# A change to a kernel

A Trainium2 kernel in raw Bass. Each change is traced through the code before it is run; then its result is given, and at the end why.

## The inputs

From the reference program:

~~~python
kernel_name = 'mk_gnn_resnorm_d1_gnn_r8_5acdc9'
~~~

The reference program's inputs, by name, type and shape:

~~~text
x: float32 [12500, 256]
src: int32 [200000]
dst: int32 [200000]
L0_gnn_Wk: float32 [256, 256]
L0_gnn_bk: float32 [256]
L0_gnn_Wq: float32 [256, 256]
L0_gnn_bq: float32 [256]
L0_gnn_Wv: float32 [256, 256]
L0_gnn_bv: float32 [256]
L0_gnn_Wa: float32 [256, 256]
L0_gnn_ba: float32 [256]
L0_gnn_rel_att: float32 [8, 32, 32]
L0_gnn_rel_msg: float32 [8, 32, 32]
L0_gnn_rel_pri: float32 [8]
L0_gnn_skip: float32 []
~~~

## The kernel

This version passes the check below. Parts that the changes do not touch are left out, as marked.

~~~python
from contextlib import ExitStack
import math
import concourse.bass as bass
from concourse import mybir
ALU = mybir.AluOpType
ACT = mybir.ActivationFunctionType
AX = mybir.AxisListType
F32 = mybir.dt.float32
BF16 = mybir.dt.bfloat16
I32 = mybir.dt.int32
P = 128
G = 15
C = P * G
R3 = 3
BIG = 1e30
EPS = 1e-5
PAIRS = [(g, min(2, G - g)) for g in range(0, G, 2)]
NQ = len(PAIRS)
FOURS = [(g, min(4, G - g)) for g in range(0, G, 4)]
NT = len(FOURS)
PRE = 5
class Tile2:
    def __init__(self, turn, off):
        self.turn, self.off, self.par = turn, off, off % 2
    def done(self, per=1, credit=0, back=0):
        return self.turn * (2 * per) + ((self.off + 1) * per + credit - back)
    def landed(self, per=16):
        return self.turn * per + (self.off // 2 + 1) * per
    def next(self):
        return Tile2(self.turn, self.off + 1)
class Chunk:
    def __init__(self, turn, off):
        self.turn, self.off, self.slot = turn, off, off % R3
    def at(self, per=1, j=None):
        return self.turn * (R3 * per) + ((self.off + PRE) * per + (per if j is None else j))
    def landed(self, per=16, ahead=0):
        return self.turn * per + (self.off // R3 + 1 + ahead) * per
    def number(self):
        return self.turn * R3 + self.off
    def plus(self, k):
        return Chunk(self.turn, self.off + k)
def gnn_program(nc, x, src, dst, Wk, bk, Wq, bq, Wv, bv, Wa, ba, rel_att, rel_msg, rel_pri, skip, out):
    N, D = x.shape
    E = src.shape[0]
    H, DK, _ = rel_att.shape
# ... lines 46 to 52 left out
    SM = R3 * ((W + JX + 2) // R3)
# ... lines 54 to 58 left out
    EP = 2 + E + TAIL
    NPAIR = -(-N // (2 * P))
    PL = NPAIR // 2
    assert NPAIR == 2 * PL + 1
    KC = 3 * G + 2
    with ExitStack() as ctx:
        def sb(name, shape, dt=F32):
            return ctx.enter_context(nc.sbuf_tensor(name, shape, dt))
# ... lines 67 to 70 left out
        res_dram = nc.dram_tensor("res_rows", (N + P, D), F32, kind="Internal").ap()
# ... lines 72 to 75 left out
        bank = [ctx.enter_context(nc.psum_tensor(f"bank{i}", [P, 512], F32)) for i in range(8)]
        ps_q = bank[0:3]
        ps_agg = bank[3]
        ps_oh = bank[4:6]
        ps_small = bank[6]
        ps_wf = bank[7]
        TAILT = ps_small[0:H, 0:P]
# ... lines 83 to 89 stand in the diff
        SLOT = G * KP
        def on_kv(slot, first, shape, dt=F32):
            steps, run = [], 1
            for n in reversed(shape[1:]):
                steps.insert(0, [run, n])
                run *= n
            if dt == BF16:
                whole = bass.AP(kv, slot * SLOT + first, [[R3 * SLOT, shape[0]], [1, run // 2]]).bitcast(BF16)
                return whole.rearrange("p (a b c) -> p a b c", a=shape[1], b=shape[2])
            ap = bass.AP(kv, slot * SLOT + first, [[R3 * SLOT, shape[0]]] + steps)
# ... lines 100 to 116 left out
        iota_w = on_kv(1, 6500, [P, P])
        padi = on_kv(2, 0, [16, 2 * (TAIL // 16)], I32)
        xt = on_kv(2, 2700, [P, 2, 2, D])
        xT = on_kv(2, 3724, [P, 2, 512])
        kvs = on_kv(2, 4748, [P, 2, 2, 2 * D])
        res = on_kv(2, 6796, [P, 2, 2, D]) if 6796 + 1024 <= SLOT else on_kv(1, 6700, [P, 2, 2, D])
# ... lines 123 to 129 stand in the diff
        bkv = sb("bkv", [P, 2 * D])
        wq = sb("wq", [P, 2, D])
        bq_w = sb("bq_w", [P, D])
        wa = sb("wa", [P, 2, D])
        ba_w = sb("ba_w", [P, D])
        skc = sb("skc", [P, 5])
        thr = sb("thr", [P, 4])
        ones = sb("ones", [P, P])
# ... lines 138 to 153 left out
        table_b = sb("table_b", [KC, G, P], BF16)
# ... lines 155 to 160 left out
        codes = sb("codes", [P, KC], BF16)
        codesT = sb("codesT", [KC, R3, P], BF16)
        onehot = sb("onehot", [P, G, P])
# ... lines 164 to 170 left out
        mlc = sb("mlc", [P, 2, H])
        mlT = sb("mlT", [H, R3, 2 * P])
# ... lines 173 to 198 left out
        consts = sem("consts")
# ... lines 200 to 202 left out
        dve_setup = sem("dve_setup")
        fold_in = sem("fold_in")
        fold_mm = sem("fold_mm")
        fold_cp = sem("fold_cp")
# ... lines 207 to 211 left out
        x_in = [sem("x_in0"), sem("x_in1")]
# ... lines 213 to 223 left out
        res_sum = sem("res_sum")
        res_out = [sem("res_out0"), sem("res_out1")]
# ... lines 226 to 232 left out
        def event(name, per=1, first=0):
            s = sem(name)
            prefill.append((s, (first + PRE) * per))
            return s
        u_rdy = event("u_rdy")
        sq_rdy = event("sq_rdy")
        hi_rdy = event("hi_rdy")
# ... lines 240 to 246 stand in the diff
        same_rdy = event("same_rdy")
        msk_rdy = event("msk_rdy")
        run_rdy = event("run_rdy")
        one_rdy = event("one_rdy")
        mlc_rdy = event("mlc_rdy")
        mlT_cp = event("mlT_cp")
        q_edge = event("q_edge", NQ)
        q_used = event("q_used", NQ)
        tail_rdy = event("tail_rdy")
        tail_T = event("tail_T")
        across_rdy = event("across_rdy")
        carry_T = event("carry_T")
        d_rdy = event("d_rdy")
        ex_rdy = event("ex_rdy")
        w_rdy = event("w_rdy", NT)
        agg_done = event("agg_done", NT, -1)
        acc_rdy = event("acc_rdy", 1, -1)
        carry_out = event("carry_out", 16, 0)
        carry_in = event("carry_in", 32, 0)
        tn_rdy = event("tn_rdy", 1, -1)
        tn_T = event("tn_T", 1, -1)
# ... lines 268 to 274 stand in the diff
        def bc(ap, axis, n):
            shape = list(ap.shape)
            return ap.unsqueeze(axis).to_broadcast(shape[:axis] + [n] + shape[axis:])
        def flat(t):
            return t.rearrange("p h g -> p (h g)")
        def back(t, width, first, n, rows=None):
            return bass.AP(t, first, [[width, rows or t.shape[0]], [-1, n]])
        def turns(eng):
# ... lines 283 to 289 stand in the diff
        def rows1(t, base):
            return bass.AP(t.tensor, base, [[t.shape[1], P], [1, t.shape[1]]])
        STEP = 2 * P * D
        block = ctx.enter_context(nc.Block())
        @block.sync
        def _(sp):
# ... lines 296 to 309 left out
            sp.dma_start(skc[:, 0:1], bass.AP(skip.tensor, 0, [[0, P], [1, 1]])).then_inc(wts_in, 16)
# ... lines 311 to 325 left out
            sp.dma_start(rows1(res_dram, N * D), zero_rows).then_inc(zeros_in, 16)
            for k in range(2):
                sp.dma_start(bass.AP(q_dram.tensor, N * QW + k * (QW // 2), [[QW, P], [1, QW // 2]]),
                             zero_rows[:, 0:QW // 4].bitcast(BF16)).then_inc(zeros_in, 16)
            def load_tile(t, base):
                sp.wait_ge(x_T, t.done())
                sp.nop(nofuse=True)
# ... lines 333 to 355 stand in the diff
            for k in range(2):
                sp.wait_ge(q_out[k], 16 * (PL + 2 - k))
                sp.wait_ge(res_out[k], 16 * (PL + 2 - k))
            def load_chunk(c, s):
                first = sp.value_load(base_i[0:1, bass.ds(s, 1)], min_val=0, max_val=EP - C - 2)
                second = sp.snap(first + 1)
                rows = sp.value_load(query_i[0:1, bass.ds(s + 2, 1)], min_val=0, max_val=N * QW)
                sp.wait_ge(q_used, c.plus(-R3).at(NQ))
                sp.nop(nofuse=True)
                sp.dma_start(dst_l[:, c.slot], bass.AP(dst_pad.tensor, first, [[G, P], [1, G + 2]]))\
# ... lines 366 to 368 left out
                sp.wait_ge(q_edge, c.plus(-R3).at(NQ))
                sp.nop(nofuse=True)
                sp.dma_start(qs[:, c.slot].rearrange("p k d -> p (k d)"), rows1(q_dram, rows)).then_inc(q_in[c.slot], 16)
            def load_residual(c, s):
                rows = sp.value_load(res_i[0:1, bass.ds(s + 2, 1)], min_val=0, max_val=N * D)
                sp.wait_ge(yy_rdy, c.plus(-R3).at())
                sp.nop(nofuse=True)
                sp.dma_start(xr[:, c.slot], rows1(res_dram, rows)).then_inc(xr_in[c.slot], 16)
            def carry_sums(c, s):
                row = sp.value_load(row_i[0:1, bass.ds(s + 1, 1)], min_val=0, max_val=(P - 1) * WC)
                more = sp.snap(row + D)
                sp.wait_ge(acc_rdy, c.plus(-1).at())
# ... lines 381 to 409 left out
            sp.wait_ge(out_done, Chunk(n, -1).at(32))
            sp.nop(nofuse=True)
            sp.dma_start(out[N - P:N], last_dram[P:2 * P]).then_inc(last_out, 16)
            sp.wait_ge(idx_in[2], Chunk(n, 2).landed(32))
            sp.nop(nofuse=True)
            sp.wait_ge(q_in[2], Chunk(n, 2).landed())
# ... lines 416 to 418 left out
        def _(pool):
# ... lines 420 to 424 left out
            pool.memset(knots[:, 0:1], N).then_inc(pool_knots, 1)
            pool.memset(knots[:, 1:3], N - 1).then_inc(pool_knots, 1)
# ... lines 427 to 430 left out
            pool.memset(ones[:, :], 1.0).then_inc(consts, 1)
            after(pool.memset(ident[:, :], 0.0))
            pool.affine_select(out=ident[:, :], in_=ident[:, :], compare_op=ALU.not_equal, fill=1.0,
                               base=0, pattern=[[-1, P]], channel_multiplier=1).then_inc(consts, 1)
            pool.iota(thr[:, 0:1], pattern=[[0, 1]], base=0, channel_multiplier=P,
                      allow_small_or_imprecise_dtypes=True).then_inc(consts, 1)
            pool.iota(thr[:, 1:2], pattern=[[0, 1]], base=0, channel_multiplier=1,
                      allow_small_or_imprecise_dtypes=True).then_inc(consts, 1)
# ... lines 439 to 446 stand in the diff
            pool.iota(nu[:, :], pattern=[[-1, P]], base=P, channel_multiplier=0,
                      allow_small_or_imprecise_dtypes=True).then_inc(consts, 1)
            pool.iota(pickr[:, 0:1], pattern=[[0, 1]], base=0, channel_multiplier=1,
                      allow_small_or_imprecise_dtypes=True).then_inc(consts, 1)
            after(pool.memset(lower, 1.0))
            pool.affine_select(out=lower, in_=lower, compare_op=ALU.is_gt, fill=0.0,
                               base=0, pattern=[[1, P]], channel_multiplier=-1).then_inc(consts, 1)
            pool.memset(codes[:, :], 1.0).then_inc(consts, 1)
            for k in range(2):
                pool.wait_ge(kv_out[k], 16 * (PL + 2 - k))
                pool.wait_ge(q_out[k], 16 * (PL + 2 - k))
                pool.wait_ge(res_out[k], 16 * (PL + 2 - k))
# ... lines 459 to 461 left out
            def gather(c):
                pool.wait_ge(idx_in[c.slot], c.landed(32))
                pool.nop(nofuse=True)
                for t, (g0, gn) in enumerate(FOURS):
                    pool.wait_ge(agg_done, c.plus(-R3).at(NT, t + 1))
# ... lines 467 to 481 left out
        def _(pe):
# ... lines 483 to 487 left out
            for k in range(3):
                last = nc.tensor.matmul(bank[1 + k][:, 0:SM], cmp[:, k * P:(k + 1) * P], act_a, start=True, stop=True)
# ... lines 490 to 493 left out
            for k in range(4):
                for a in range(2):
# ... lines 496 to 500 left out
                    last = nc.tensor.matmul(bank[2 * k + 1][:, a * P:(a + 1) * P], bwide[:, k, a], r,
                                            start=True, stop=True)
                last.then_inc(fold_mm, 1)
            def transpose_x(t):
                pe.wait_ge(x_in[t.par], t.landed())
                pe.wait_ge(x_Tc, t.done())
                for j in range(2):
                    for kh in range(2):
                        last = nc.tensor.transpose(bank[t.par][:, (2 * j + kh) * P:(2 * j + kh + 1) * P],
                                                   xt[:, t.par, j, kh * P:(kh + 1) * P], ident[:, :])
                last.then_inc(x_T, 1)
            def project(t):
                pe.wait_ge(x_Tc, t.done(credit=2))
                pe.wait_ge(kv_add, t.done())
                pe.wait_ge(q_add, t.done())
                for j in range(2):
                    for kh in range(2):
                        last = nc.tensor.matmul(bank[2 + 2 * t.par + j][:, :],
                                                xT[:, t.par, (2 * j + kh) * P:(2 * j + kh + 1) * P],
                                                wkv[:, kh], start=(kh == 0), stop=(kh == 1))
                    for kh in range(2):
                        last = nc.tensor.matmul(bank[6 + t.par][:, j * D:(j + 1) * D],
                                                xT[:, t.par, (2 * j + kh) * P:(2 * j + kh + 1) * P],
                                                wq[:, kh], start=(kh == 0), stop=(kh == 1))
                last.then_inc(kv_mm, 1)
            pe.wait_ge(fold_cp, 4)
            transpose_x(Tile2(0, 0))
            with pe.Fori(0, PL) as i:
                for b in range(2):
                    transpose_x(Tile2(i, b).next())
                    project(Tile2(i, b))
            project(Tile2(PL, 0))
# ... lines 533 to 555 stand in the diff
                                            codesT[:, k.slot], start=True, stop=True)
                last.then_inc(ohT_mm, 1)
            def spread_q(k, q):
                g0, gn = PAIRS[q]
                if q == 0:
                    pe.wait_ge(q_in[k.slot], k.landed())
                if q % 2 == 0:
                    pe.wait_ge(ohT_cp, k.at(NT, q // 2 + 1))
                pe.wait_ge(q_used, k.at(NQ, q - 2))
                for g in range(g0, g0 + gn):
                    for part in range(3):
                        last = nc.tensor.matmul(ps_q[(k.slot * NQ + q) % 3][:, (g - g0) * D:(g - g0 + 1) * D],
                                                onehotT[:, k.slot, g], qs[:, k.slot, part],
                                                start=(part == 0), stop=(part == 2))
                last.then_inc(q_edge, 1)
            def tails_T(c):
                pe.wait_ge(tail_rdy, c.at())
                nc.tensor.transpose(TAILT, bmax[:, :, G - 1], ident[:, :])
                nc.tensor.transpose(HEADT, bmax[:, :, 0], ident[:, :]).then_inc(tail_T, 1)
            def carries_T(c):
                pe.wait_ge(across_rdy, c.at())
                pe.nop(nofuse=True)
                nc.tensor.transpose(CARRY[:, 0:H], xs[:, 0:P], ident[0:H, 0:H])
                nc.tensor.transpose(FIRST, xs[:, P:P + 1], ident[0:H, 0:H])
                nc.tensor.transpose(CARRY[:, H:2 * H], ys[:, 1:P + 1], ident[0:H, 0:H]).then_inc(carry_T, 1)
            def aggregate(c, t):
                g0, gn = FOURS[t]
                if t == 0:
                    pe.wait_ge(acc_rdy, c.plus(-1).at())
                pe.wait_ge(oh_cp, c.at(NT, t + 1))
                pe.wait_ge(w_rdy, c.at(NT, t + 1))
                for g in range(g0, g0 + gn):
# ... lines 588 to 595 stand in the diff
                    last = nc.tensor.transpose(WFA[:, kh * P:(kh + 1) * P], tn[:, kh * P:(kh + 1) * P], ident[:, :])
                last.then_inc(tn_T, 1)
            def finish_mm(p):
                pe.wait_ge(tT_cp, p.at())
                pe.wait_ge(yy_rdy, p.plus(-1).at())
                nc.tensor.matmul(WFB, tT[:, 0:P], wa[:, 0], start=True, stop=False)
                nc.tensor.matmul(WFB, tT[:, P:2 * P], wa[:, 1], start=False, stop=True).then_inc(y_mm, 1)
# ... lines 603 to 610 stand in the diff
                spread_q(Chunk(0, 1), q)
            n = turns(pe)
            with pe.Fori(0, n) as i:
                for b in range(R3):
                    c = Chunk(i, b)
# ... lines 616 to 641 stand in the diff
            act.wait_ge(wts_in, N_WTS)
            nc.scalar.activation(skc[:, 1:2], skc[:, 0:1], ACT.Exp, scale=-1.0).then_inc(skip_exp, 1)
            def copy_xT(t):
                act.wait_ge(x_T, t.done(credit=2))
                act.wait_ge(kv_mm, t.done())
                nc.scalar.activation(xT[:, t.par], bank[t.par][:, :], ACT.Copy).then_inc(x_Tc, 1)
            def store_tile(t, base):
                act.wait_ge(kv_add, t.done(credit=2))
                act.dma_start(rows2(kv_dram, base), kvs[:, t.par]).then_inc(kv_out[t.par], 16)
            def query_part(t, part):
                if part == 0:
                    act.wait_ge(q_add, t.done(credit=2))
                    act.wait_ge(q_out[t.par], t.landed())
                    nc.scalar.activation(qb[:, t.par, :, 0:D], qf[:, t.par], ACT.Copy).then_inc(q_hi, 1)
                else:
                    act.wait_ge(q_rest, t.done(credit=2))
                    nc.scalar.activation(qb[:, t.par, :, D:2 * D], qrest[:, t.par], ACT.Copy).then_inc(q_mid, 1)
# ... lines 659 to 678 stand in the diff
            store_q(t, (N - 2 * P) * QW)
            count = [0]
            K_ACT, STEPS0 = 0, 0
            def lapped(ins):
                count[0] += 1
                ins.then_inc(astep, 1)
# ... lines 685 to 687 left out
            def edge_codes(k, at):
                got = lapped(nc.scalar.activation(nbw[:, :], nbw_t[:, bass.ds(k.number(), 1)], ACT.Copy))
                act.wait_ge(idx_in[k.slot], k.landed(32))
                act.wait_ge(lo_rdy, k.plus(-1).at())
                settle(at, got)
                nc.scalar.activation(u[:, k.slot], dst_l[:, k.slot], ACT.Relu, scale=-1.0, bias=nbw[:, 0:1])\
                    .then_inc(u_rdy, 1)
                act.wait_ge(code_T, k.plus(-1).at())
                act.wait_ge(u_rdy, k.at())
                nc.scalar.activation(codes[:, 0:G], u[:, k.slot, 1:G + 1], ACT.Copy)
            def square_high(k):
                act.wait_ge(sq_rdy, k.at())
                nc.scalar.activation(codes[:, G:2 * G], sq[:, :], ACT.Copy).then_inc(hi_rdy, 1)
            def masks(k, at):
                act.wait_ge(same_rdy, k.at())
                nc.scalar.activation(msk[:, :], same[:, :], ACT.Copy, scale=BIG, bias=-BIG).then_inc(msk_rdy, 1)
                act.wait_ge(tail_rdy, k.plus(-R3).at())
                act.wait_ge(msk_rdy, k.at())
                inner = runs[:, k.slot, 0:H * G].rearrange("p (h g) -> p h g", h=H)[:, :, 1:G]
                nc.scalar.activation(inner, bc(msk[:, 1:G], 1, H), ACT.Copy)
                nc.scalar.activation(link[:, :], msk[:, 0:G + 1:G], ACT.Copy, bias=-BIG).then_inc(run_rdy, 1)
            def link_masks(k):
                act.wait_ge(one_rdy, k.at())
                nc.scalar.activation(mlc[:, :, :], bc(msk[:, 0:G + 1:G], 2, H), ACT.Identity, bias=one_run[:, 0:1])\
# ... lines 712 to 731 stand in the diff
                act.wait_ge(ohT_mm, k.at(NT, t + 1))
                if t == 0:
                    act.wait_ge(q_edge, k.plus(-R3).at(NQ))
                nc.scalar.activation(onehotT[:, k.slot, g0:g0 + gn].rearrange("p g k -> p (g k)"),
                                     ps[:, 0:gn * P], ACT.Relu).then_inc(ohT_cp, 1)
            def copy_sums(p):
                act.wait_ge(agg_done, p.at(NT))
                act.wait_ge(carry_out, p.at(16))
                act.wait_ge(tn_rdy, p.plus(-1).at())
                nc.scalar.activation(acc[:, :], ps_agg[:, 0:WC], ACT.Copy).then_inc(acc_rdy, 1)
            def weights(c):
                act.wait_ge(d_rdy, c.at())
                nc.scalar.activation(kv[:, c.slot, :, 2 * D:2 * D + H], dexp[:, :, :], ACT.Exp).then_inc(ex_rdy, 1)
            def copy_tT(p):
                act.wait_ge(tn_T, p.at())
                act.wait_ge(y_mm, p.plus(-1).at())
                nc.scalar.activation(tT[:, :], WFA, ACT.Copy).then_inc(tT_cp, 1)
            def statistics(p, at):
                cols = ln[:, p.slot]
                act.wait_ge(yy_rdy, p.at())
                act.wait_ge(fin_done, p.plus(-R3).at())
                mean = lapped(nc.scalar.activation(scratch[:, :], yy[:, p.slot], ACT.Copy, scale=-1.0 / (16 * D),
                                                   accum_out=cols[:, 0:1]))
                settle(at, mean)
                var = lapped(nc.scalar.activation(scratch[:, :], yy[:, p.slot], ACT.Square, scale=1.0 / 16,
                                                  bias=cols[:, 0:1], accum_out=cols[:, 4:5]))
                settle(at, var)
                half = lapped(nc.scalar.activation(cols[:, 1:2], cols[:, 4:5], ACT.Identity, scale=0.5,
                                                   bias=lnc[:, 0:1]))
                settle(at, half)
                nc.scalar.activation(cols[:, 2:3], cols[:, 1:2].bitcast(I32), ACT.Exp, scale=-math.log(2.0) / (1 << 24),
                                     bias=lnc[:, 1:2]).then_inc(var_rdy, 1)
            def layer_norm(p):
                act.wait_ge(norm_rdy, p.at())
                nc.scalar.activation(yy[:, p.slot], yy[:, p.slot], ACT.Identity, scale=ln[:, p.slot, 7:8],
                                     bias=ln[:, p.slot, 3:4]).then_inc(fin_done, 1)
            assert D == 256
            act.wait_ge(setup_done, 1)
            c0 = Chunk(0, 0)
            for b in range(2):
                k = Chunk(0, b)
# ... lines 773 to 780 stand in the diff
            K_ACT = 4 * R3
            n = turns(act)
            with act.Fori(0, n) as i:
                count[0] = 0
# ... lines 785 to 816 stand in the diff
            def after(ins):
                step[0] += 1
                ins.then_inc(dve_setup, 1)
                v.wait_ge(dve_setup, step[0])
            v.wait_ge(consts, N_CONST)
# ... lines 822 to 825 left out
            after(v.tensor_tensor(tcol[:, 0:1], tcol[:, 0:1], tcol[:, 8:9], ALU.mult))
# ... lines 827 to 830 left out
            v.scalar_tensor_tensor(out=tcol[:, 4:5], in0=tcol[:, 3:4], scalar=1.0, in1=tcol[:, 2:3], op0=ALU.add,
                                   op1=ALU.mult).then_inc(tab_in, 1)
# ... lines 833 to 909 left out
            for a in range(2):
                last = v.tensor_scalar(rfold[:, 2, a], ident[:, :], pcol[:, a:a + 1], 1.0 / math.sqrt(DK),
# ... lines 912 to 914 left out
            last.then_inc(fold_in, 1)
# ... lines 916 to 919 left out
            for k, (wt, off, bt) in enumerate(((wkv, 0, bkv), (wkv, D, bkv), (wq, 0, bq_w), (wa, 0, ba_w))):
                v.wait_ge(fold_mm, k + 1)
                folded = bank[2 * k][:, :].rearrange("p (a c) -> p a c", a=2)
                bias = bank[2 * k + 1][:, 0:D]
                if k == 1:
# ... lines 925 to 927 left out
                    last = v.tensor_copy(bt[:, off:off + D].rearrange("p (d h) -> p d h", h=H),
                                         bias.rearrange("p (h d) -> p d h", h=H))
                elif k == 0:
                    after(v.tensor_copy(wt[:, :, off:off + D], folded))
                    last = v.tensor_copy(bt[:, off:off + D], bias)
                elif k == 2:
                    after(v.tensor_copy(wt[:, :, :], folded))
                    last = v.tensor_copy(bt[:, :], bias)
                else:
                    after(v.tensor_scalar(wt[:, :, :], folded, skc[:, 3:4], None, ALU.mult))
# ... lines 938 to 943 stand in the diff
                                bc(bq_w[:, :], 1, 2), ALU.add).then_inc(q_add, 1)
                v.wait_ge(kv_out[t.par], t.landed())
                for j in range(2):
                    last = v.tensor_tensor(kvs[:, t.par, j], bank[2 + 2 * t.par + j][:, :], bkv[:, :], ALU.add)
                last.then_inc(kv_add, 1)
# ... lines 949 to 961 stand in the diff
            add_bias(Tile2(PL, 0))
            count = [0]
            mark = {}
            K_DVE, STEPS0 = 0, 0
            def lapped(ins):
# ... lines 967 to 971 left out
            def squares(k):
                v.wait_ge(u_rdy, k.at())
                v.tensor_tensor(sq[:, :], u[:, k.slot, 1:G + 1], u[:, k.slot, 1:G + 1], ALU.mult).then_inc(sq_rdy, 1)
            def sames(k):
                v.tensor_tensor(same[:, :], u[:, k.slot, 1:G + 2], u[:, k.slot, 0:G + 1], ALU.is_equal).then_inc(same_rdy, 1)
            def heads_a(k):
                mark["eq"] = lapped(v.tensor_tensor(headm[:, k.slot], bc(u[:, k.slot, 1:G + 1], 1, 2),
                                                    bc(u[:, k.slot, 1:G + 1:G - 1], 2, G), ALU.is_equal))
            def square_low(k):
                v.wait_ge(hi_rdy, k.at())
                v.tensor_tensor(codes[:, 2 * G:3 * G], sq[:, :], codes[:, G:2 * G], ALU.subtract).then_inc(lo_rdy, 1)
            def heads_b(k, at):
                v.wait_ge(run_rdy, k.at())
                settle(at, mark["eq"])
                lapped(v.scalar_tensor_tensor(out=headm[:, k.slot], in0=headm[:, k.slot], scalar=BIG,
                                              in1=bc(link[:, :], 2, G), op0=ALU.mult, op1=ALU.add))
            def one_runs(k):
                v.tensor_reduce(one_run[:, :], msk[:, 1:G], AX.X, ALU.min).then_inc(one_rdy, 1)
            def multiply(k, q):
                g0, gn = PAIRS[q]
                v.wait_ge(gat[k.slot][q], k.landed(16 * gn))
                v.wait_ge(q_edge, k.at(NQ, q + 1))
                v.tensor_tensor(prod[:, q // 2 % 2, g0 % 4:g0 % 4 + gn], kv[:, k.slot, g0:g0 + gn, 0:D],
                                ps_q[(k.slot * NQ + q) % 3][:, 0:gn * D].rearrange("p (g d) -> p g d", d=D),
                                ALU.mult).then_inc(q_used, 1)
            def scores(k, t):
                g0, gn = FOURS[t]
                v.wait_ge(q_used, k.at(NQ, min(2 * t + 2, NQ)))
                mark["scores"] = lapped(v.tensor_reduce(score[:, k.slot, :, g0:g0 + gn].rearrange("p h g -> p g h"),
                                                        prod[:, t % 2, 0:gn].rearrange("p g (h d) -> p g h d", d=DK),
                                                        AX.X, ALU.add))
                if t == 0:
                    mark["scores0"] = mark["scores"]
# ... lines 1005 to 1015 left out
            def across(c, at):
                b = c.slot
                v.wait_ge(mlT_cp, c.at())
                v.wait_ge(tail_T, c.at())
                lapped(v.tensor_tensor_scan(xs[:, 1:P + 1], mlT[:, b, 0:P], TAILT, -BIG, ALU.add, ALU.max))
                v.tensor_tensor_scan(back(ys, P + 1, P - 1, P, H), back(mlT, R3 * 2 * P, (2 * b + 2) * P - 1, P),
                                     back(ps_small, 512, 2 * P - 1, P, H), -BIG, ALU.add, ALU.max)\
                    .then_inc(across_rdy, 1)
            def carried(c):
                v.wait_ge(carry_T, c.at())
                mark["tu"] = lapped(v.tensor_tensor(tu[:, :, :, :],
                                                    bc(CARRY.rearrange("p (k h) -> p k h", k=2), 3, G),
                                                    bc(headm[:, c.slot], 2, H), ALU.add))
            def either(at):
                settle(at, mark["tu"])
                mark["either"] = lapped(v.tensor_tensor(tu[:, 1], tu[:, 0], tu[:, 1], ALU.max))
            def top(c, at):
                settle(at, mark["either"])
                v.wait_ge(tail_rdy, c.at())
                mark["top"] = lapped(v.tensor_tensor(tu[:, 1], tu[:, 1], bmax[:, :, :], ALU.max))
            def distance(c, at):
                settle(at, mark["top"])
                v.tensor_tensor(dexp[:, :, :], score[:, c.slot].rearrange("p h g -> p g h"),
                                tu[:, 1].rearrange("p h g -> p g h"), ALU.subtract).then_inc(d_rdy, 1)
            def first_max(c):
                settle(c, mark["scores0"])
                v.wait_ge(carry_T, c.at())
                lapped(v.tensor_copy(score[0:1, c.plus(1).slot, :, 0], FIRST))
# ... lines 1044 to 1054 left out
            def weigh(c, t):
                g0, gn = FOURS[t]
                if t == 0:
                    v.wait_ge(ex_rdy, c.at())
                    v.wait_ge(carry_in, c.at(32))
                vals = kv[:, c.slot, g0:g0 + gn, D:2 * D].rearrange("p g (d h) -> p g d h", h=H)
                ins = v.tensor_tensor(vals, vals, bc(kv[:, c.slot, g0:g0 + gn, 2 * D:2 * D + H], 2, DK), ALU.mult)
                if t == 0:
                    mark["weigh"] = lapped(ins)
                else:
                    ins.then_inc(w_rdy, 1)
            def first_weight(c, at):
                settle(at, mark["weigh"])
                first = kv[0:1, c.slot, 0, 2 * D:2 * D + H]
                v.tensor_tensor(first, first, z_first[0:1, :], ALU.mult).then_inc(w_rdy, 1)
# ... lines 1070 to 1093 left out
            v.memset(ps_agg[:, :], 0.0).then_inc(agg_done, NT)
# ... lines 1095 to 1113 left out
            with v.Fori(0, n) as i:
                count[0] = 0
                for b in range(R3):
                    c = Chunk(i, b)
                    p, n1, n2 = c.plus(-1), c.plus(1), c.plus(2)
                    old = c.plus(-2)
                    settle(c, count[0])
                    forward(c)
# ... lines 1122 to 1162 stand in the diff
            count[0] = 0
            settle(end, 0)
            for k in range(5):
                rstd_step(Chunk(n, -2), end, k)
            norm_a(p)
            norm_b(end)
            norm_c(p, end)
# ... lines 1170 to 1188 left out
~~~

## The check

Each version is built for the chip and then run in the instruction-level simulator with its race detector on. The run must end, and the outputs must be finite and agree with the reference within bounds. A version can fail by a data race, a semaphore race, a deadlock, NaN or inf, wrong values, a read of memory that it has not written, or a refusal by the build. The simulator fills memory that was never written with NaN and refuses most reads of bytes that still belong to an earlier tile.

## Change 1, to the kernel above

~~~diff
--- before.py
+++ after.py
@@ -83,7 +83,8 @@
         HEADT = ps_small[0:H, P:2 * P]
         CARRY = ps_small[:, 2 * P:2 * P + 2 * H]
         FIRST = ps_small[0:1, 2 * P + 2 * H:2 * P + 3 * H]
-        CODET = ps_oh[0][:, 2 * P:2 * P + P // 2].bitcast(BF16)[0:KC, :]
+        CODET = ps_wf[:, D:D + P // 2].bitcast(BF16)[0:KC, :]
+        MASKT = ps_wf[0:H, 0:2 * P]
         WFA = ps_wf[:, 0:D]
         WFB = ps_wf[:, D:2 * D]
         kv = sb("kv", [P, R3, G, KP])
@@ -123,7 +124,6 @@
         assert 2 * (TAIL // 16) <= 2700 and 6796 <= SLOT and SM <= 300 and 6700 + 1024 <= SLOT
         ident = sb("ident", [P, P])
         ident_b = sb("ident_b", [P, P], BF16)
-        nu_p = sb("nu_p", [P, P])
         bcol = sb("bcol", [P, 4, 2])
         pcol = sb("pcol", [P, 2])
         wkv = sb("wkv", [P, 2, 2 * D])
@@ -240,7 +240,8 @@
         lo_rdy = event("lo_rdy")
         code_T = event("code_T")
         code_cp = event("code_cp")
-        oh_abs = event("oh_abs", NT)
+        oh_mm = event("oh_mm", NT)
+        mask_T = event("mask_T")
         oh_cp = event("oh_cp", NT)
         ohT_mm = event("ohT_mm", NT)
         ohT_cp = event("ohT_cp", NT)
@@ -268,7 +269,7 @@
         tT_cp = event("tT_cp", 1, -1)
         y_mm = event("y_mm", 1, -1)
         yy_rdy = event("yy_rdy", 1, -1)
-        var_rdy = event("var_rdy", 1, -1)
+        var_rdy = event("var_rdy", 1, -2)
         norm_rdy = event("norm_rdy", 1, -2)
         fin_done = event("fin_done", 1, -2)
         out_done = event("out_done", 32, -2)
@@ -283,7 +284,7 @@
             eng.wait_ge(tables, 1)
             return eng.value_load(cnt_i[0:1, 0:1], min_val=1, max_val=SM // R3 - 1)
         N_WTS = 16 * (4 + 4 + HPB + 1 + 2 * HPB)
-        N_CONST = 12
+        N_CONST = 11
         def rows2(t, base):
             d = t.shape[1]
             return bass.AP(t.tensor, base, [[d, P], [P * d, 2], [1, d]])
@@ -333,23 +334,13 @@
                 sp.wait_ge(res_sum, t.done())
                 sp.nop(nofuse=True)
                 sp.dma_start(xt[:, t.par], rows2(x, base)).then_inc(x_in[t.par], 16)
-            def store_res(t, base):
-                sp.wait_ge(res_sum, t.done(credit=2))
-                sp.nop(nofuse=True)
-                sp.dma_start(rows2(res_dram, base), res[:, t.par]).then_inc(res_out[t.par], 16)
             load_tile(Tile2(0, 0), 0)
             load_tile(Tile2(0, 1), STEP)
             with sp.Fori(0, PL - 1) as i:
                 for b in range(2):
-                    x_here = sp.snap(i * (2 * STEP) + b * STEP)
                     x_next = sp.snap(i * (2 * STEP) + (b + 2) * STEP)
                     load_tile(Tile2(i, b + 2), x_next)
-                    store_res(Tile2(i, b), x_here)
             load_tile(Tile2(PL, 0), (N - 2 * P) * D)
-            for b in range(2):
-                store_res(Tile2(PL - 1, b), (2 * PL - 2 + b) * STEP)
-            sp.wait_ge(res_out[1], 16 * (PL + 1))
-            store_res(Tile2(PL, 0), (N - 2 * P) * D)
             n = turns(sp)
             sp.wait_ge(pads_in, 96)
             sp.wait_ge(zeros_in, 48)
@@ -439,8 +430,6 @@
             pool.iota(iota_s, pattern=[[1, SM]], base=0, channel_multiplier=0,
                       allow_small_or_imprecise_dtypes=True).then_inc(consts, 1)
             pool.iota(iota_w, pattern=[[P, P]], base=P, channel_multiplier=0,
-                      allow_small_or_imprecise_dtypes=True).then_inc(consts, 1)
-            pool.iota(nu_p[:, :], pattern=[[-1, P]], base=P, channel_multiplier=0,
                       allow_small_or_imprecise_dtypes=True).then_inc(consts, 1)
             pool.iota(grid[:, :], pattern=[[-1, G]], base=0, channel_multiplier=1,
                       allow_small_or_imprecise_dtypes=True).then_inc(consts, 1)
@@ -533,23 +522,35 @@
             pe.wait_ge(kv_add, 2 * PL + 3)
             pe.wait_ge(q_add, 2 * PL + 3)
             def codes_T(k):
-                pe.wait_ge(ohT_cp, k.plus(-1).at(NT, NT - 1))
+                pe.wait_ge(yy_rdy, k.plus(-4).at())
                 pe.wait_ge(lo_rdy, k.at())
                 pe.nop(nofuse=True)
-                nc.tensor.transpose(CODET, codes[:, :], ident_b[:, :])
+                nc.tensor.transpose(CODET, codes[:, :], ident_b[:, :]).then_inc(code_T, 1)
+            def masks_T(k):
+                pe.wait_ge(code_cp, k.at())
                 pe.wait_ge(mlc_rdy, k.at())
                 pe.nop(nofuse=True)
                 for m in range(2):
-                    last = nc.tensor.transpose(ps_oh[0][0:H, m * P:(m + 1) * P], mlc[:, m], ident[:, :])
-                last.then_inc(code_T, 1)
-            def onehotT_unit(k, t):
+                    last = nc.tensor.transpose(MASKT[:, m * P:(m + 1) * P], mlc[:, m], ident[:, :])
+                last.then_inc(mask_T, 1)
+            def onehot_unit(c, t):
+                g0, gn = FOURS[t]
+                if t < 2:
+                    pe.wait_ge(ohT_cp, c.plus(1).at(NT, NT - 1 + t))
+                else:
+                    pe.wait_ge(oh_cp, c.at(NT, t - 1))
+                nc.tensor.matmul(ps_oh[t % 2][:, 0:gn * P], codesT[:, c.slot],
+                                 table_b[:, g0:g0 + gn].rearrange("k g n -> k (g n)"), start=True, stop=True)\
+                    .then_inc(oh_mm, 1)
+            def onehotT_unit(k, t, first=False):
                 g0, gn = FOURS[t]
                 pe.wait_ge(code_cp, k.at())
-                pe.wait_ge(mlT_cp, k.at())
                 if t >= 2:
                     pe.wait_ge(ohT_cp, k.at(NT, t - 1))
+                elif first:
+                    pe.wait_ge(ohT_cp, k.plus(-1).at(NT, NT - 1 + t))
                 else:
-                    pe.wait_ge(ohT_cp, k.plus(-1).at(NT, NT - 1 + t))
+                    pe.wait_ge(oh_cp, k.plus(-2).at(NT, NT - 1 + t))
                 ps = ps_oh[t % 2]
                 for g in range(g0, g0 + gn):
                     last = nc.tensor.matmul(ps[:, (g - g0) * P:(g - g0 + 1) * P], table_b[:, g],
@@ -588,8 +589,9 @@
                     last = nc.tensor.matmul(ps_agg[:, 0:WC], onehot[:, g], kv[:, c.slot, g, D:D + WC],
                                             start=(g == 0), stop=(g == G - 1))
                 last.then_inc(agg_done, 1)
-            def finish_T(p):
+            def finish_T(p, lead):
                 pe.wait_ge(tn_rdy, p.at())
+                pe.wait_ge(mlT_cp, p.plus(lead).at())
                 pe.wait_ge(tT_cp, p.plus(-1).at())
                 pe.wait_ge(yy_rdy, p.plus(-1).at())
                 for kh in range(2):
@@ -603,8 +605,9 @@
             for b in range(2):
                 k = Chunk(0, b)
                 codes_T(k)
+                masks_T(k)
                 for t in range(NT):
-                    onehotT_unit(k, t)
+                    onehotT_unit(k, t, first=True)
             for q in range(NQ):
                 spread_q(Chunk(0, 0), q)
             for q in range(3):
@@ -616,26 +619,31 @@
                     p, n1, n2 = c.plus(-1), c.plus(1), c.plus(2)
                     tails_T(c)
                     spread_q(n1, 3)
+                    onehot_unit(c, 0)
                     spread_q(n1, 4)
+                    onehot_unit(c, 1)
                     carries_T(c)
+                    spread_q(n1, 5)
+                    onehot_unit(c, 2)
                     codes_T(n2)
-                    spread_q(n1, 5)
-                    finish_T(p)
+                    onehot_unit(c, 3)
                     spread_q(n1, 6)
+                    masks_T(n2)
                     onehotT_unit(n2, 0)
+                    aggregate(c, 0)
+                    finish_T(p, 3)
+                    onehotT_unit(n2, 1)
+                    spread_q(n1, 7)
+                    aggregate(c, 1)
                     finish_mm(p)
-                    spread_q(n1, 7)
-                    onehotT_unit(n2, 1)
-                    aggregate(c, 0)
                     onehotT_unit(n2, 2)
-                    aggregate(c, 1)
                     onehotT_unit(n2, 3)
                     spread_q(n2, 0)
                     aggregate(c, 2)
                     spread_q(n2, 1)
+                    spread_q(n2, 2)
                     aggregate(c, 3)
-                    spread_q(n2, 2)
-            finish_T(Chunk(n, -1))
+            finish_T(Chunk(n, -1), 2)
             finish_mm(Chunk(n, -1))
         @block.scalar
         def _(act):
@@ -659,20 +667,27 @@
             def store_q(t, base):
                 act.wait_ge(q_low, t.done(credit=2))
                 act.dma_start(rows2(q_dram, base), qb[:, t.par]).then_inc(q_out[t.par], 16)
+            def store_res(t, base):
+                act.wait_ge(res_sum, t.done(credit=2))
+                act.dma_start(rows2(res_dram, base), res[:, t.par]).then_inc(res_out[t.par], 16)
             copy_xT(Tile2(0, 0))
             with act.Fori(0, PL) as i:
                 for b in range(2):
                     t = Tile2(i, b)
                     kv_here = act.snap(i * (4 * STEP) + b * 2 * STEP)
                     q_here = act.snap(i * (4 * P * QW) + b * 2 * P * QW)
+                    x_here = act.snap(i * (2 * STEP) + b * STEP)
                     copy_xT(t.next())
+                    store_res(t, x_here)
                     query_part(t, 0)
                     store_tile(t, kv_here)
                     query_part(t, 1)
                     store_q(t, q_here)
             act.wait_ge(kv_out[1], 16 * (PL + 1))
             act.wait_ge(q_out[1], 16 * (PL + 1))
+            act.wait_ge(res_out[1], 16 * (PL + 1))
             t = Tile2(PL, 0)
+            store_res(t, (N - 2 * P) * D)
             query_part(t, 0)
             store_tile(t, (N - 2 * P) * 2 * D)
             query_part(t, 1)
@@ -712,20 +727,18 @@
                     .then_inc(mlc_rdy, 1)
             def copy_codes(k):
                 act.wait_ge(code_T, k.at())
-                act.wait_ge(ohT_mm, k.plus(-R3).at(NT))
+                act.wait_ge(oh_mm, k.plus(-R3).at(NT))
                 nc.scalar.activation(codesT[:, k.slot], CODET, ACT.Copy).then_inc(code_cp, 1)
+            def copy_masks(k):
+                act.wait_ge(mask_T, k.at())
                 act.wait_ge(across_rdy, k.plus(-R3).at())
-                nc.scalar.activation(mlT[:, k.slot], ps_oh[0][0:H, 0:2 * P], ACT.Copy).then_inc(mlT_cp, 1)
-            def onehot_rows(c, t):
+                nc.scalar.activation(mlT[:, k.slot], MASKT, ACT.Copy).then_inc(mlT_cp, 1)
+            def copy_onehot(c, t):
                 g0, gn = FOURS[t]
+                act.wait_ge(oh_mm, c.at(NT, t + 1))
                 act.wait_ge(agg_done, c.plus(-1).at(NT, t + 1))
-                for g in range(g0, g0 + gn):
-                    last = nc.scalar.activation(onehot[:, g], nu_p[:, :], ACT.Abs, scale=-1.0,
-                                                bias=u[:, c.slot, g + 1:g + 2])
-                last.then_inc(oh_abs, 1)
-                act.wait_ge(oh_abs, c.at(NT, t + 1))
-                group = onehot[:, g0:g0 + gn].rearrange("p g k -> p (g k)")
-                nc.scalar.activation(group, group, ACT.Relu, scale=-1.0, bias=ones[:, 0:1]).then_inc(oh_cp, 1)
+                nc.scalar.activation(onehot[:, g0:g0 + gn].rearrange("p g k -> p (g k)"),
+                                     ps_oh[t % 2][:, 0:gn * P], ACT.Relu).then_inc(oh_cp, 1)
             def copy_onehotT(k, t):
                 g0, gn = FOURS[t]
                 ps = ps_oh[t % 2]
@@ -773,8 +786,9 @@
                 edge_codes(k, c0)
                 square_high(k)
                 masks(k, c0)
+                copy_codes(k)
                 link_masks(k)
-                copy_codes(k)
+                copy_masks(k)
                 for t in range(NT):
                     copy_onehotT(k, t)
             STEPS0 = count[0]
@@ -785,32 +799,34 @@
                 for b in range(R3):
                     c = Chunk(i, b)
                     p, n1, n2 = c.plus(-1), c.plus(1), c.plus(2)
+                    edge_codes(n2, c)
                     copy_sums(p)
-                    edge_codes(n2, c)
-                    onehot_rows(c, 0)
+                    copy_onehot(c, 0)
+                    statistics(c.plus(-2), c)
+                    copy_onehot(c, 1)
                     square_high(n2)
                     masks(n2, c)
+                    copy_onehot(c, 2)
+                    weights(c)
+                    copy_codes(n2)
+                    copy_onehot(c, 3)
+                    link_masks(n2)
+                    copy_masks(n2)
+                    copy_onehotT(n2, 0)
                     layer_norm(c.plus(-2))
-                    link_masks(n2)
-                    copy_codes(n2)
-                    onehot_rows(c, 1)
-                    weights(c)
                     copy_tT(p)
-                    copy_onehotT(n2, 0)
-                    onehot_rows(c, 2)
                     copy_onehotT(n2, 1)
-                    statistics(p, c)
-                    onehot_rows(c, 3)
                     copy_onehotT(n2, 2)
                     copy_onehotT(n2, 3)
                 assert count[0] == K_ACT, count
             p, end = Chunk(n, -1), Chunk(n, 0)
             count[0] = 0
             copy_sums(p)
-            layer_norm(Chunk(n, -2))
-            copy_tT(p)
-            statistics(p, end)
-            layer_norm(p)
+            for old in (Chunk(n, -2), p):
+                if old.off == -1:
+                    copy_tT(p)
+                statistics(old, end)
+                layer_norm(old)
         @block.vector
         def _(v):
             step = [0]
@@ -938,6 +954,10 @@
                     last = v.tensor_scalar(bt[:, :], bias, skc[:, 3:4], None, ALU.mult)
                 last.then_inc(fold_cp, 1)
             def add_bias(t):
+                v.wait_ge(x_in[t.par], t.landed())
+                v.wait_ge(res_out[t.par], t.landed())
+                v.scalar_tensor_tensor(out=res[:, t.par], in0=xt[:, t.par], scalar=skc[:, 4:5], in1=bc(ba_w[:, :], 1, 2),
+                                       op0=ALU.mult, op1=ALU.add).then_inc(res_sum, 1)
                 v.wait_ge(kv_mm, t.done(credit=2))
                 v.wait_ge(q_low, t.done())
                 v.tensor_tensor(qf[:, t.par], bank[6 + t.par][:, :].rearrange("p (j d) -> p j d", j=2),
@@ -949,13 +969,10 @@
                 v.wait_ge(q_hi, t.done(credit=2))
                 v.wait_ge(q_mid, t.done())
                 v.tensor_tensor(qrest[:, t.par], qf[:, t.par], qb[:, t.par, :, 0:D], ALU.subtract).then_inc(q_rest, 1)
-                v.wait_ge(x_in[t.par], t.landed())
-                v.wait_ge(res_out[t.par], t.landed())
-                v.scalar_tensor_tensor(out=res[:, t.par], in0=xt[:, t.par], scalar=skc[:, 4:5], in1=bc(ba_w[:, :], 1, 2),
-                                       op0=ALU.mult, op1=ALU.add).then_inc(res_sum, 1)
                 v.wait_ge(q_mid, t.done(credit=2))
                 v.tensor_tensor(qb[:, t.par, :, 2 * D:3 * D], qrest[:, t.par], qb[:, t.par, :, D:2 * D], ALU.subtract)\
                     .then_inc(q_low, 1)
+            v.wait_ge(fold_cp, 4)
             with v.Fori(0, PL) as i:
                 for b in range(2):
                     add_bias(Tile2(i, b))
@@ -1122,41 +1139,41 @@
                     multiply(n1, 0)
                     backward(c, c)
                     multiply(n1, 1)
+                    squares(n2)
+                    sames(n2)
                     scores(n1, 0)
-                    squares(n2)
+                    across(c, c)
+                    heads_a(n2)
+                    square_low(n2)
+                    multiply(n1, 2)
+                    carried(c)
+                    heads_b(n2, c)
+                    either(c)
+                    first_max(c)
+                    top(c, c)
+                    one_runs(n2)
+                    distance(c, c)
+                    multiply(n1, 3)
+                    scores(n1, 1)
                     norm_a(p)
-                    sames(n2)
+                    weigh(c, 0)
                     norm_b(c)
-                    heads_a(n2)
+                    first_weight(c, c)
                     norm_c(p, c)
-                    across(c, c)
+                    weigh(c, 1)
+                    multiply(n1, 4)
                     rstd_step(old, c, 0)
-                    multiply(n1, 2)
+                    multiply(n1, 5)
                     rstd_step(old, c, 1)
-                    square_low(n2)
+                    scores(n1, 2)
                     rstd_step(old, c, 2)
-                    multiply(n1, 3)
+                    weigh(c, 2)
                     rstd_step(old, c, 3)
-                    carried(c)
+                    multiply(n1, 6)
                     rstd_step(old, c, 4)
-                    first_max(c)
-                    either(c)
-                    scores(n1, 1)
-                    top(c, c)
-                    heads_b(n2, c)
-                    distance(c, c)
-                    one_runs(n2)
-                    multiply(n1, 4)
-                    multiply(n1, 5)
-                    scores(n1, 2)
-                    weigh(c, 0)
+                    multiply(n1, 7)
                     residual(p)
-                    first_weight(c, c)
-                    weigh(c, 1)
-                    multiply(n1, 6)
-                    multiply(n1, 7)
                     scores(n1, 3)
-                    weigh(c, 2)
                     weigh(c, 3)
                 assert count[0] == K_DVE, count
             p, end = Chunk(n, -1), Chunk(n, 0)
~~~

### Trace

1. The hunks, in order.
- CODET moves from `ps_oh[0]` to `ps_wf[:, D:D + P // 2]` (bank 7). The new MASKT is `ps_wf[0:H, 0:2 * P]`, over WFA.
- `nu_p` goes, with its iota; N_CONST goes from 12 to 11.
- `oh_abs` goes; `oh_mm` (NT per chunk) and `mask_T` arrive; `var_rdy` gets first -2.
- `store_res` moves from the SP queue to the ACT queue.
- PE: `codes_T` is split from `masks_T`, `onehot_unit` is new, and `onehotT_unit` and `finish_T` get other waits. The PE loop is reordered.
- ACT: `copy_codes` is split from `copy_masks`, and `copy_onehot` replaces `onehot_rows`. `statistics` runs on c-2, with a new tail.
- DVE: the `res` sum moves to the head of `add_bias`, after a new `fold_cp` wait. The main loop is reordered.

2. Constants. One iota with `.then_inc(consts, 1)` leaves and N_CONST falls by one, so the count balances. `nu_p` served the Abs activation, which is gone; no printed use remains.

3. Shapes of the new matmul. lhsT `codesT[:, c.slot]` is [47,128], and rhs `table_b[:, g0:g0+gn]` is [47, up to 512]. The output is 128 edges by up to 512 fp32, one bank. It is the transpose of the `onehotT` product, followed by the same Relu, so `onehot[:, g]` holds edge rows by node columns, as `aggregate` needs. Both operands are BF16 in SBUF. `codesT` for chunk 0 comes from the prologue's `copy_codes(0)`.

4. Could `codesT` be overwritten too early? `copy_codes(k)` waits `oh_mm` at k-3 with all NT. For k=0 the target is 2*4+4=12 against a prefill of 20. For k=3 it is 24, reached by `onehot_unit(0, 3)`. The `onehotT` matmuls of that chunk came earlier on PE, and the Trainium skill's TensorE page says matmuls start and complete in program order.

5. Banks 4 and 5. `onehot_unit(c, 0)` waits `ohT_cp` of c+1 at j=3, so unit 2 (bank 4) has been copied; t=1 waits j=4. Units t=2 and t=3 wait `oh_cp` j=1 and j=2, the earlier copy of the same bank. `onehotT_unit(n2, 0)` waits `oh_cp` of c at 3, and t=1 at 4. In the prologue, `first=True` restores the chain on `ohT_cp`. Each PE write follows the ACT read of its bank.

6. Bank 7 has four users. In trip c, `codes_T(n2)` waits `yy_rdy` of n2-4 = c-2, so DVE `residual(c-2)` has read WFB. Then `masks_T` waits `code_cp(n2)`, `finish_T(p, 3)` waits `mlT_cp` of p+3 = n2, and `finish_mm` waits `tT_cp(p)`. The next `codes_T` waits `yy_rdy(p)`. First trip: c=0 asks `yy_rdy` 4, which is the prefill; c=1 asks 5, from `residual(-1)`. The tail `finish_T(Chunk(n,-1), 2)` names chunk 3n+1, the last one whose masks were copied.

7. Does prologue `codes_T(1)` collide with `copy_masks(0)`? Its `yy_rdy` target, 3, is met from the start. Before it, PE runs `onehotT_unit(0, 3)`, which waits `ohT_cp` for two copies of chunk 0; ACT issues those after `copy_masks(0)`. `lo_rdy(1)` also follows ACT `square_high(1)`. The skill's PSUM page calls the ScalarE queue strict FIFO, and `run_rdy` already speaks for an unmarked earlier ACT write. The dense phase's last use of bank 7 is closed by the `kv_add` and `q_add` waits.

8. Codes and masks. `edge_codes(n2)` waits `code_T(n1)`, now raised by the transpose that reads `codes`. `link_masks(n2)` overwrites `mlc` after ACT has waited `mask_T(n1)` in `copy_masks(n1)`. `link` is rewritten after `same_rdy(n2)`, which DVE raises after `heads_b(n1)`.

9. Statistics. The prefill of `var_rdy` is now 3. `rstd_step` of chunk -2 needs 4 by the numbering, and `statistics(Chunk(0,-2))` raises it early in trip 0. That call waits `yy_rdy` 4, prefilled, and reads `yy` slot 1. The former `layer_norm(-2)` read that slot as well, so it had to be initialised; the setup lines are left out. `act.wait_ge(setup_done, 1)` and the prologue's DVE waits stand before the new read. Lapped counts: one in `edge_codes` and three in `statistics` make 4 per chunk, 12 per turn, equal to K_ACT. In the tail ACT handles n-2, then p, with `copy_tT(p)` between; DVE does `rstd_step` of n-2 first, then the norms of p.

10. Is there a cycle in the loop?
- ACT reaches `square_high(n2)` after `copy_onehot(c,1)`, which needs PE only up to `onehot_unit(c,1)` and `multiply(n1,1)`.
- `across` needs `tail_T` and an older `mlT_cp`; then `square_low`, `carried`, `heads_b` and `distance` run.
- `distance` releases `weights(c)`, whose ACT predecessor `copy_onehot(c,2)` needs `onehot_unit(c,2)`. On PE that follows `spread_q(n1,5)`, needing only multiplies 0 to 2.
- `spread_q(n1,6)` needs multiplies 0 to 3; `masks_T` needs `copy_codes` and `link_masks`.
- `aggregate(c,0)` needs `first_weight`, which DVE reaches after `norm_b`. `finish_T(p)` needs `norm_c`.
- `layer_norm(c-2)` needs `rstd_step` 4, after `multiply(n1,6)`, whose spread is already past.
- `copy_tT(p)` then frees `finish_mm(p)`; `multiply(n1,7)` needs `spread_q(n1,7)`, which stands before `finish_mm`.
No edge turns back. The SP loop order is left out, so its place for output stores relative to `carry_sums` cannot be checked.

11. DVE buffers. `prod` alternates: `scores(n1,0)` precedes multiply 4, `scores(n1,1)` precedes 6, and `scores(n1,2)` follows 5. `ps_q` wraps without a gap since 3*8 is a multiple of 3. `first_max` keeps its `scores0` settle and its `carry_T` wait. The list of lapped calls is only permuted, so K_DVE is unchanged.

12. Dense phase. `res_sum` now follows `x_in` and `res_out`; `v.wait_ge(fold_cp, 4)` covers `ba_w` and all fold matmuls, so an overlay of `res` cannot meet their reads. `load_tile` still waits `res_sum`. ACT stores after `copy_xT(t.next())`, which needs `transpose_x(t+1)` and `project(t-1)`. The tail's `res_out[1]` wait at 16*(PL+1) equals 16 prefill plus PL stores, guarding the overlapping rows. SP and Pool keep their final `res_out` waits.

13. Forecast. The riskiest access is the bank 7 sharing, closed by `yy_rdy`, `code_cp`, `mlT_cp` and `tT_cp` in a ring. What remains open is the unprinted initialisation of `yy` slot 1 and the unprinted SP order. A pass is expected.

Verdict before the run: it passes the check (chance of passing: 77 in 100).

### Result

The version passed the check. It also gave the right result on a Trainium2 chip.

## Why change 1 passed

A near version failed with a data race:

~~~text
RaceCondition: Single-core race (core 0)
READ(ba_w) without proper synchronization with prior op WRITE(ba_w) which is DVE instruction #150, but this READ is only synchronized with DVE instructions through #149.
Prior Instruction I-2766 : DVE TensorScalarPtr wait:S[dve_setup]>=84 out=[dt.float32@ba_w_set:[[256, 128], [1, 256]]] in=[dt.float32@bank7_set:[[512, 128], [1, 256]], dt.float32@skc_set+3:[[5, 128], [1, 1]]] op0=AluOpType.mult reverse0=False op1=AluOpType.bypass reverse1=False apply_transpose=False is_tensor_scalar_addr=False is_scalar_tensor_tensor=False is_tensor_tensor_scan=False negate_second_output=False  update:S[fold_cp]++1
[cut]
~~~

From that version to this one:

~~~diff
--- before.py
+++ after.py
@@ -973,4 +973,5 @@
                 v.tensor_tensor(qb[:, t.par, :, 2 * D:3 * D], qrest[:, t.par], qb[:, t.par, :, D:2 * D], ALU.subtract)\
                     .then_inc(q_low, 1)
+            v.wait_ge(fold_cp, 4)
             with v.Fori(0, PL) as i:
                 for b in range(2):
~~~

The change moves the `res` sum to the head of `add_bias`, so the first DVE instruction of the dense loop now reads `bc(ba_w[:, :], 1, 2)`. The last instruction of the fold loop writes `ba_w`: `v.tensor_scalar(bt[:, :], bias, skc[:, 3:4], None, ALU.mult)`, with `last.then_inc(fold_cp, 1)`. Both run on DVE, but queue order is no fence: the Trainium skill's VectorE page says the DRAIN does not make a same-engine read-after-write safe.

In the old order the sum stood after `v.wait_ge(kv_mm, t.done(credit=2))`. PE raises `kv_mm` only after its own `pe.wait_ge(fold_cp, 4)`, so that wait carried the order. At the new place only `x_in` and `res_out` stand before the read, and neither follows the `ba_w` write. The added `v.wait_ge(fold_cp, 4)` does: the loop increments `fold_cp` four times, the fourth on that write.

The near version lacks only this line. Its message names READ(ba_w) against DVE instruction #150, I-2766, a multiply from `bank7` by `skc` that updates `fold_cp`; the read is synchronized only through #149. The message cuts off the reader, which is likely the first `res` sum.

The trace in hindsight. The forecast was right. Step 12 decided it: it names `v.wait_ge(fold_cp, 4)` as what "covers `ba_w`". Step 13 ranks the bank 7 sharing as riskiest; the near version's run shows the `ba_w` read failing without its line, while no run of a broken bank 7 ring is shown. Steps 9 and 10 left open the initialisation of `yy` slot 1 and the SP order, both on left-out lines; the pass settles both for the simulator, and the chip run gave the right result.

To carry over. When an instruction moves ahead of a wait, check whether that wait, through another engine, also ordered an earlier write on the same DVE queue that the instruction reads; DVE queue order does not cover a read-after-write.
